# A change to a kernel

A Trainium2 kernel in raw Bass. Each change is traced through the code before it is run; then its result is given, and at the end why.

## The inputs

The reference program's inputs, by name, type and shape:

~~~text
r_dense_features: float32 [2048, 128]
ids: int32 [2048, 26]
tbl_0: float32 [1250, 128]
tbl_1: float32 [125000, 128]
tbl_2: float32 [1000, 128]
tbl_3: float32 [1000, 128]
tbl_4: float32 [12500, 128]
tbl_5: float32 [1000, 128]
tbl_6: float32 [12500, 128]
tbl_7: float32 [1000, 128]
tbl_8: float32 [1250, 128]
tbl_9: float32 [1000, 128]
tbl_10: float32 [1250, 128]
tbl_11: float32 [1250, 128]
tbl_12: float32 [1250, 128]
tbl_13: float32 [1000, 128]
tbl_14: float32 [1250, 128]
tbl_15: float32 [1250, 128]
tbl_16: float32 [1250, 128]
tbl_17: float32 [1000, 128]
tbl_18: float32 [1000, 128]
tbl_19: float32 [1000, 128]
tbl_20: float32 [12500, 128]
tbl_21: float32 [1000, 128]
tbl_22: float32 [1000, 128]
tbl_23: float32 [1250, 128]
tbl_24: float32 [1250, 128]
tbl_25: float32 [12500, 128]
W_top1: float32 [607, 512]
b_top1: float32 [512]
W_top2: float32 [512, 256]
b_top2: float32 [256]
W_top3: float32 [256, 1]
~~~

## The kernel

This version passes the check below.

~~~python
from contextlib import ExitStack
import concourse.bass as bass
from concourse import mybir
P = 128
Q = 32
F32 = mybir.dt.float32
F32R = mybir.dt.float32r
I32 = mybir.dt.int32
ACT = mybir.ActivationFunctionType
ALU = mybir.AluOpType
PICKED = (2, 3, 17, 18, 19, 21)
def runs(fields):
    out = []
    for at, f in enumerate(fields):
        if out and out[-1][1] + out[-1][2] == f:
            out[-1][2] += 1
        else:
            out.append([at, f, 1])
    return out
def part(n, places, i):
    return range(n * i // places, n * (i + 1) // places)
def dlrm_tower(nc, dense, ids, ids_t, tables, w_top1, b_top1, w_top2, b_top2, w_top3, out):
    B, D = dense.shape
    F = len(tables)
    NF = F + 1
    H1, H2 = w_top1.shape[1], w_top2.shape[1]
    U = 4
    BS = U * P
    BLOCKS = B // BS
    NG = 4
    NCOL = 28
    CH = NCOL // 4
    UG = 8
    UNITS = P // (NG * UG)
    N1, N2 = H1 // P, H2 // P
    turned = [f for f in range(NF) if f not in PICKED]
    TG = 4
    TGROUPS = -(-len(turned) // TG)
    NT = TGROUPS * U // 2
    NP = len(PICKED)
    V = tables[PICKED[0]].shape[0]
    VC = 8
    VP = V // VC
    RING = 4
    LOOKS = NP * VC
    TILE_LOOKS = LOOKS // 2 // U
    TILE_PLACES = 2 + UNITS
    LAYER_LOOKS = LOOKS - U * TILE_LOOKS
    L1_PLACES = 3
    LAYER_PLACES = 1 + N1 * L1_PLACES + 1 + N1 + 1
    assert all(tables[f].shape[0] == V for f in PICKED) and V == VC * VP and VP <= P and VC % RING == 0
    assert D == P and F < NCOL <= Q and B == BLOCKS * BS and TGROUPS * U % 2 == 0 and BLOCKS > 1
    with ExitStack() as ctx:
        def sb(name, shape, dt=F32):
            return ctx.enter_context(nc.sbuf_tensor(name, shape, dt))
        def psum(name, shape):
            return ctx.enter_context(nc.psum_tensor(name, shape, F32))
        def sem(name):
            return ctx.enter_context(nc.semaphore(name))
        ident = sb("ident", [P, P])
        ids_sb = sb("ids_sb", [P, B // P, F], I32)
        ids_now = sb("ids_now", [P, U, F], I32)
        rows = sb("rows", [P, U, len(turned), D])
        xt = sb("xt", [P, P, Q])
        looked = sb("looked", [P, 2, NP, BS])
        raw = sb("raw", [VP, 2, VC, D])
        tbl_hi = sb("tbl_hi", [VP, 2, VC, D], F32R)
        tbl_lo = sb("tbl_lo", [VP, 2, VC, D], F32R)
        ids_row = sb("ids_row", [P, 2, BS], I32)
        onehot = sb("onehot", [VP, RING, BS], F32R)
        row_no = sb("row_no", [P, VC])
        feat = sb("feat", [P, CH, P])
        feat_hi = sb("feat_hi", [P, CH, BS], F32R)
        feat_lo = sb("feat_lo", [P, CH, BS], F32R)
        x_hi = sb("x_hi", [P, BS], F32R)
        x_lo = sb("x_lo", [P, BS], F32R)
        w1_hi = sb("w1_hi", [P, CH, H1], F32R)
        w1_lo = sb("w1_lo", [P, CH, H1], F32R)
        w1x_hi = sb("w1x_hi", [P, H1], F32R)
        w1x_lo = sb("w1x_lo", [P, H1], F32R)
        w2 = sb("w2", [P, N1, H2])
        w3 = sb("w3", [P, N2])
        b1 = sb("b1", [P, N1])
        b2 = sb("b2", [P, N2])
        h1 = sb("h1", [P, N1, BS])
        h2 = sb("h2", [P, N2, BS])
        y = sb("y", [1, BS])
        late = U - 2
        assert 2 * len(turned) * D >= (CH + 2) * H1
        w1_raw = rows[:, late:U].rearrange("p u f d -> p (u f d)")[:, 0:(CH + 2) * H1]\
            .rearrange("p (c n) -> p c n", n=H1)
        ps_t = [psum(f"ps_t{i}", [P, TG * P]) for i in range(2)]
        ps_g = [psum(f"ps_g{i}", [P, UG, P]) for i in range(2)]
        ps_m, ps_l = psum("ps_m", [P, BS]), psum("ps_l", [P, BS])
        ident_zero, ident_ready = sem("ident_zero"), sem("ident_ready")
        row_no_ready = sem("row_no_ready")
        pads_ready = sem("pads_ready")
        w1_zero, w1_loaded, wx_loaded = sem("w1_zero"), sem("w1_loaded"), sem("wx_loaded")
        wx_summed, w1_hi_ready, w1_lo_ready = sem("wx_summed"), sem("w1_hi_ready"), sem("w1_lo_ready")
        wr_loaded = sem("wr_loaded")
        ids_loaded, ids_copied = sem("ids_loaded"), sem("ids_copied")
        tiles_begun = sem("tiles_begun")
        dense_loaded = [sem(f"dense_loaded{u}") for u in range(U)]
        gathered = [sem(f"gathered{u}") for u in range(U)]
        slot_free = sem("slot_free")
        raw_loaded = [sem(f"raw_loaded{i}") for i in range(2)]
        hi_ready, lo_ready = sem("hi_ready"), sem("lo_ready")
        onehot_ready = sem("onehot_ready")
        onehot_begun = sem("onehot_begun")
        l_ready, l_free = sem("l_ready"), sem("l_free")
        m_ready, m_free = sem("m_ready"), sem("m_free")
        filled = sem("filled")
        t_ready = [sem(f"t_ready{i}") for i in range(2)]
        t_free = [sem(f"t_free{i}") for i in range(2)]
        g_ready = sem("g_ready")
        g_free = [sem(f"g_free{i}") for i in range(2)]
        f_hi_ready, f_lo_ready = sem("f_hi_ready"), sem("f_lo_ready")
        y_stored = sem("y_stored")
        block = ctx.enter_context(nc.Block())
        def pair_row(a, b):
            return D + F + a * (F - 1) - a * (a - 1) // 2 + b - a - 1
        def before(k):
            return 2 if k >= 2 else k + NP - max(x for x in range(NP) if x % 2 == k % 2)
        def turns_done(i, s, u):
            return NT * s + len(range(i, TGROUPS * (u + 1), 2)) + 1
        def tile_looks(u, i):
            return [u * TILE_LOOKS + x for x in part(TILE_LOOKS, TILE_PLACES, i)]
        def layer_looks(i):
            return [U * TILE_LOOKS + x for x in part(LAYER_LOOKS, LAYER_PLACES, i)]
        @block.gpsimd
        def _(pool):
            pool.wait_ge(ident_zero, 1)
            nc.gpsimd.affine_select(out=ident[:, :], in_=ident[:, :], compare_op=ALU.not_equal, fill=1.0,
                                    base=0, pattern=[[-1, P]], channel_multiplier=1).then_inc(ident_ready, 1)
            nc.gpsimd.iota(row_no[:, :], pattern=[[1, VC]], base=0, channel_multiplier=VC,
                           allow_small_or_imprecise_dtypes=True).then_inc(row_no_ready, 1)
            pool.wait_ge(ids_loaded, 16)
            with pool.Fori(0, BLOCKS) as s:
                for u in range(U):
                    pool.wait_ge(slot_free, U * s + u + 1)
                    nc.gpsimd.tensor_copy(ids_now[:, u, :], ids_sb[:, U * s + u, :]).then_inc(ids_copied, 1)
                    pool.wait_ge(ids_copied, U * s + u + 1)
                    pool.sem_inc(tiles_begun, 1)
                    for at, f in enumerate(turned[:-1]):
                        pool.indirect_dma_start(
                            rows[:, u, at, :], None, tables[f],
                            bass.IndirectOffsetOnAxis(ids_now[:, u, f:f + 1], 0)).then_inc(gathered[u], 16)
        @block.sync
        def _(sp):
            def load_lookup(blk, k, first=False):
                b, f = k % 2, PICKED[k]
                if not (first and k < 2):
                    sp.wait_ge(onehot_ready, VC * (NP * blk + k - before(k) + 1))
                src = tables[f].rearrange("(p c) d -> p c d", c=VC)
                most = VP // 16 * 16
                sp.dma_start(raw[0:most, b], src[0:most]).then_inc(raw_loaded[b], 16)
                sp.dma_start(raw[most:VP, b], src[most:VP]).then_inc(raw_loaded[b], 16)
                sp.dma_start(ids_row[:, b, :], ids_t[f:f + 1, bass.ds(blk * BS, BS)].broadcast_to([P, BS]))\
                    .then_inc(raw_loaded[b], 16)
            sp.dma_start(ids_sb[:, :, :], ids.rearrange("(t p) f -> p t f", p=P)).then_inc(ids_loaded, 16)
            for k in range(NP):
                load_lookup(0, k, first=True)
            with sp.Fori(0, BLOCKS - 1) as s:
                for k in range(NP):
                    load_lookup(s + 1, k)
            sp.wait_ge(y_stored, 16 * (BLOCKS + 1))
        def move_transposed(eng, copy, parity, s, u, groups):
            for k in groups:
                m = TGROUPS * u + k
                if m % 2 != parity:
                    continue
                group = turned[TG * k:TG * k + TG]
                eng.wait_ge(t_ready[parity], NT * s + m // 2 + 1)
                for at, f, n in runs(group):
                    last = copy(xt[:, :, f:f + n],
                                ps_t[parity][:, at * P:(at + n) * P].rearrange("p (f b) -> p b f", f=n))
                last.then_inc(t_free[parity], 1)
        def move_gram(eng, copy, mine, quads, s, u, v):
            eng.wait_ge(g_ready, UNITS * (U * s + u) + v + 1)
            for q in quads:
                for j in range(4):
                    src = ps_g[v % 2][Q * q:Q * q + Q, :, q * NCOL:(q + 1) * NCOL]\
                        .rearrange("p i (c j) -> p j i c", j=4)[:, j]
                    b = v * NG * UG + q
                    dst = feat[Q * j:Q * j + Q, :, b:b + NG * (UG - 1) + 1:NG].rearrange("p c i -> p i c")
                    last = copy(dst, src)
            last.then_inc(g_free[mine], 1)
        @block.vector
        def _(dve):
            def move_looked(blk, k):
                dve.wait_ge(l_ready, NP * blk + k + 1)
                nc.vector.tensor_copy(looked[:, blk % 2, k, :], ps_l[:, :]).then_inc(l_free, 1)
            def make_onehots(blk, chunks):
                for x in chunks:
                    k, c = divmod(x, VC)
                    b = k % 2
                    if c == 0:
                        dve.wait_ge(hi_ready, NP * blk + k + 1)
                        nc.vector.tensor_tensor(tbl_lo[:, b], raw[:, b], tbl_hi[:, b].bitcast(F32),
                                                ALU.subtract).then_inc(lo_ready, 1)
                    dve.wait_ge(onehot_begun, LOOKS * blk + x + 1)
                    nc.vector.tensor_tensor(onehot[:, c % RING, :], ids_row[0:VP, b, :],
                                            row_no[0:VP, c:c + 1].broadcast_to([VP, BS]),
                                            ALU.is_equal).then_inc(onehot_ready, 1)
                    if c == 0 and k > 0:
                        move_looked(blk, k - 1)
            def block_steps(s, look):
                for u in range(U):
                    half = TGROUPS // 2
                    if look:
                        make_onehots(s + 1, tile_looks(u, 0))
                    move_transposed(dve, nc.vector.tensor_copy, 0, s, u, range(half))
                    if look:
                        make_onehots(s + 1, tile_looks(u, 1))
                    move_transposed(dve, nc.vector.tensor_copy, 0, s, u, range(half, TGROUPS))
                    dve.wait_ge(t_free[1], turns_done(1, s, u))
                    bs = slice(u * P, (u + 1) * P)
                    nc.vector.tensor_tensor(x_lo[:, bs], xt[:, :, F], x_hi[:, bs].bitcast(F32), ALU.subtract)
                    for v in range(UNITS):
                        if look:
                            make_onehots(s + 1, tile_looks(u, 2 + v))
                        move_gram(dve, nc.vector.tensor_copy, 0, (0, 1), s, u, v)
                    dve.wait_ge(f_hi_ready, U * s + u + 1)
                    nc.vector.tensor_tensor(feat_lo[:, :, bs], feat[:, :, :], feat_hi[:, :, bs].bitcast(F32),
                                            ALU.subtract).then_inc(f_lo_ready, 1)
                if look:
                    for i in range(LAYER_PLACES):
                        make_onehots(s + 1, layer_looks(i))
                    move_looked(s + 1, NP - 1)
                else:
                    for k, (dst, bias) in enumerate([(h1[:, 1], b1[:, 1:2]), (h1[:, 3], b1[:, 3:4]),
                                                     (h2[:, 1], b2[:, 1:2])]):
                        dve.wait_ge(l_ready, NP * BLOCKS + k + 1)
                        nc.vector.tensor_scalar(dst, ps_l[:, :], bias, 0.0, ALU.add, ALU.max)\
                            .then_inc(l_free, 1)
            nc.vector.memset(ident[:, :], 0.0).then_inc(ident_zero, 1)
            dve.sem_inc(slot_free, late)
            dve.sem_inc(t_free[0], 1)
            dve.sem_inc(g_free[0], 2)
            dve.sem_inc(l_free, 1)
            dve.sem_inc(onehot_begun, RING - 1)
            nc.vector.memset(w1_raw[:, 0:CH, :], 0.0).then_inc(w1_zero, 1)
            nc.vector.memset(xt[:, :, NF:Q], 0.0).then_inc(pads_ready, 1)
            dve.wait_ge(row_no_ready, 1)
            make_onehots(0, range(LOOKS // 2))
            dve.wait_ge(wx_loaded, 32)
            nc.vector.tensor_tensor(w1_raw[:, CH, :], w1_raw[:, CH, :], w1_raw[:, CH + 1, :], ALU.add)\
                .then_inc(wx_summed, 1)
            dve.wait_ge(w1_hi_ready, 2)
            nc.vector.tensor_tensor(w1_lo[:, :, :], w1_raw[:, 0:CH, :], w1_hi[:, :, :].bitcast(F32),
                                    ALU.subtract).then_inc(w1_lo_ready, 1)
            nc.vector.tensor_tensor(w1x_lo[:, :], w1_raw[:, CH, :], w1x_hi[:, :].bitcast(F32), ALU.subtract)\
                .then_inc(w1_lo_ready, 1)
            dve.wait_ge(w1_lo_ready, 2)
            dve.sem_inc(slot_free, U - late)
            make_onehots(0, range(LOOKS // 2, LOOKS))
            move_looked(0, NP - 1)
            dve.wait_ge(wr_loaded, 16 * (N1 + N2 + N2 + 1))
            with dve.Fori(0, BLOCKS - 1) as s:
                block_steps(s, True)
            block_steps(BLOCKS - 1, False)
        @block.scalar
        def _(act):
            def split_table(blk, k, first=False):
                b = k % 2
                act.wait_ge(raw_loaded[b], 48 * (len(range(b, NP, 2)) * blk + k // 2 + 1))
                if not (first and k < 2):
                    act.wait_ge(l_ready, NP * blk + k - before(k) + 1)
                nc.scalar.copy(tbl_hi[:, b], raw[:, b]).then_inc(hi_ready, 1)
            def split_tables(blk, chunks, first=False):
                for x in chunks:
                    if x % VC == VC // 2 and x // VC + 1 < NP:
                        split_table(blk, x // VC + 1, first)
            def load_dense(s, u):
                act.dma_start(rows[:, u, len(turned) - 1, :], dense[bass.ds(s * BS + u * P, P), :])\
                    .then_inc(dense_loaded[u], 16)
            def block_steps(s, look):
                if look:
                    split_table(s + 1, 0)
                for u in range(U):
                    bs = slice(u * P, (u + 1) * P)
                    for i in range(2):
                        if look:
                            split_tables(s + 1, tile_looks(u, i))
                    move_transposed(act, nc.scalar.copy, 1, s, u, range(TGROUPS - 2))
                    act.wait_ge(l_free, NP * (s + 1) + 1)
                    for at, f, n in runs(PICKED):
                        last = nc.scalar.copy(xt[:, :, f:f + n],
                                              looked[:, s % 2, at:at + n, bs].rearrange("p f b -> p b f"))
                    last.then_inc(filled, 1)
                    m = TGROUPS * (u + 1) - 1
                    at = len(turned) - 1 - TG * (TGROUPS - 1)
                    act.wait_ge(t_ready[m % 2], NT * s + m // 2 + 1)
                    nc.scalar.copy(x_hi[:, bs], ps_t[m % 2][:, at * P:(at + 1) * P])
                    move_transposed(act, nc.scalar.copy, 1, s, u, range(TGROUPS - 2, TGROUPS))
                    for v in range(UNITS):
                        if look:
                            split_tables(s + 1, tile_looks(u, 2 + v))
                        if v == 0:
                            if u > 0:
                                act.wait_ge(f_lo_ready, U * s + u)
                            elif not look:
                                act.wait_ge(f_lo_ready, U * s)
                        move_gram(act, nc.scalar.copy, 1, (2, 3), s, u, v)
                    for i in range(2):
                        act.wait_ge(g_free[i], UNITS * (U * s + u + 1) + 2)
                    nc.scalar.copy(feat_hi[:, :, bs], feat[:, :, :]).then_inc(f_hi_ready, 1)
                    if look:
                        load_dense(s + 1, u)
                outs = [(h1[:, n], b1[:, n:n + 1]) for n in range(N1)] + [(h2[:, n], b2[:, n:n + 1])
                                                                        for n in range(N2)]
                done = (N1 + N2 + 1) * s
                place = 0
                if look:
                    split_tables(s + 1, layer_looks(0))
                    place = 1
                for k, (dst, bias) in enumerate(outs):
                    if not look and k % 2:
                        continue
                    if look:
                        n = L1_PLACES if k < N1 else N1 // N2
                        if k == N1:
                            n += 1
                        for i in range(n):
                            split_tables(s + 1, layer_looks(place + i))
                        place += n
                    done = done + 1
                    act.wait_ge(m_ready, done)
                    nc.scalar.activation(dst, ps_m[:, :], ACT.Relu, bias=bias).then_inc(m_free, 1)
                if look:
                    split_tables(s + 1, layer_looks(place))
                    assert place + 1 == LAYER_PLACES
                act.wait_ge(m_ready, done + 1)
                act.wait_ge(y_stored, 16 * (s + 1))
                nc.scalar.copy(y[:, :], ps_m[0:1, :]).then_inc(m_free, 1)
                act.wait_ge(m_free, done + 2)
                act.dma_start(out[bass.ds(s * BS, BS), :].rearrange("b o -> o b"), y[:, :]).then_inc(y_stored, 16)
            act.sem_inc(t_free[1], 1)
            act.sem_inc(g_free[1], 2)
            act.sem_inc(m_free, 1)
            act.sem_inc(y_stored, 16)
            for u in range(late):
                load_dense(0, u)
            split_table(0, 0, first=True)
            act.dma_start(w1_raw[:, CH, :], w_top1[0:D, :]).then_inc(wx_loaded, 16)
            act.dma_start(w1_raw[:, CH + 1, :], w_top1[w_top1.shape[0] - D:, :]).then_inc(wx_loaded, 16)
            act.wait_ge(w1_zero, 1)
            for a in range(F - 1):
                c, j = a // 4, a % 4
                act.dma_start(w1_raw[Q * j + a + 1:Q * j + F, c, :],
                              w_top1[pair_row(a, a + 1):pair_row(a, F - 1) + 1, :]).then_inc(w1_loaded, 16)
            for j in range(4):
                n = len(range(j, F, 4))
                act.dma_start(w1_raw[Q * j + F:Q * j + F + 1, 0:n, :],
                              w_top1[D + j:D + F:4, :].unsqueeze(0)).then_inc(w1_loaded, 16)
            act.dma_start(w2[:, :, :], w_top2.rearrange("(k p) n -> p k n", p=P)).then_inc(wr_loaded, 16)
            for k in range(N2):
                act.dma_start(w3[:, k:k + 1], w_top3[k * P:(k + 1) * P, :]).then_inc(wr_loaded, 16)
            for k in range(N1):
                act.dma_start(b1[:, k:k + 1], b_top1[k * P:(k + 1) * P].unsqueeze(1)).then_inc(wr_loaded, 16)
            for k in range(N2):
                act.dma_start(b2[:, k:k + 1], b_top2[k * P:(k + 1) * P].unsqueeze(1)).then_inc(wr_loaded, 16)
            split_tables(0, range(LOOKS // 2), first=True)
            act.wait_ge(w1_loaded, 16 * (F - 1 + 4))
            nc.scalar.copy(w1_hi[:, :, :], w1_raw[:, 0:CH, :]).then_inc(w1_hi_ready, 1)
            act.wait_ge(wx_summed, 1)
            nc.scalar.copy(w1x_hi[:, :], w1_raw[:, CH, :]).then_inc(w1_hi_ready, 1)
            split_tables(0, range(LOOKS // 2, LOOKS), first=True)
            act.wait_ge(w1_lo_ready, 2)
            for u in range(late, U):
                load_dense(0, u)
            act.wait_ge(wr_loaded, 16 * (N1 + N2 + N2 + 1))
            with act.Fori(0, BLOCKS - 1) as s:
                block_steps(s, True)
            block_steps(BLOCKS - 1, False)
        @block.tensor
        def _(pe):
            def look_up(blk, chunks):
                for x in chunks:
                    k, c = divmod(x, VC)
                    b = k % 2
                    if c == 0:
                        pe.wait_ge(l_free, NP * blk + k + 1)
                        pe.wait_ge(lo_ready, NP * blk + k + 1)
                    pe.wait_ge(onehot_ready, LOOKS * blk + x + 1)
                    nc.tensor.matmul(ps_l[:, :], tbl_hi[:, b, c, :], onehot[:, c % RING, :],
                                     start=(c == 0), stop=False).then_inc(onehot_begun, 1)
                    last = nc.tensor.matmul(ps_l[:, :], tbl_lo[:, b, c, :], onehot[:, c % RING, :],
                                            start=False, stop=(c == VC - 1))
                    if c == VC - 1:
                        last.then_inc(l_ready, 1)
            def block_steps(s, look):
                for u in range(U):
                    pe.wait_ge(dense_loaded[u], 16 * (s + 1))
                    pe.wait_ge(gathered[u], 16 * (len(turned) - 1) * (s + 1))
                    for k in range(TGROUPS):
                        m = TGROUPS * u + k
                        pe.wait_ge(t_free[m % 2], NT * s + m // 2 + 1)
                        for i in range(min(TG, len(turned) - TG * k)):
                            last = nc.tensor.transpose(ps_t[m % 2][:, i * P:(i + 1) * P],
                                                       rows[:, u, TG * k + i, :], ident[:, :])
                        last.then_inc(t_ready[m % 2], 1)
                        if look and k == TGROUPS // 2 - 1:
                            look_up(s + 1, tile_looks(u, 0))
                    if look:
                        look_up(s + 1, tile_looks(u, 1))
                    for i in range(2):
                        pe.wait_ge(t_free[i], turns_done(i, s, u))
                    pe.wait_ge(filled, U * s + u + 1)
                    for v in range(UNITS):
                        for i in range(2):
                            pe.wait_ge(g_free[i], UNITS * (U * s + u) + v + 1)
                        for i in range(UG):
                            b = (v * UG + i) * NG
                            last = nc.tensor.matmul(ps_g[v % 2][:, i, 0:NG * NCOL], xt[:, b:b + NG, :],
                                                    xt[:, b:b + NG, 0:NCOL], start=True, stop=True)
                            if v == 0 and i == 0:
                                last.then_inc(slot_free, 1)
                        last.then_inc(g_ready, 1)
                        if look:
                            look_up(s + 1, tile_looks(u, 2 + v))
                place = 0
                count = [0, 0]
                def layer_place():
                    nonlocal place
                    if look:
                        look_up(s + 1, layer_looks(place))
                    place += 1
                def bank(k):
                    if look or k % 2 == 0:
                        pe.wait_ge(m_free, (N1 + N2 + 1) * s + count[0] + 1)
                        count[0] += 1
                        return ps_m, m_ready
                    pe.wait_ge(l_free, NP * BLOCKS + count[1] + 1)
                    count[1] += 1
                    return ps_l, l_ready
                def results_read():
                    pe.wait_ge(m_free, (N1 + N2 + 1) * s + count[0] + 1)
                    if not look:
                        pe.wait_ge(l_free, NP * BLOCKS + count[1] + 1)
                layer_place()
                pe.wait_ge(f_hi_ready, U * (s + 1))
                for n in range(N1):
                    ps, ready = bank(n)
                    ns = slice(n * P, (n + 1) * P)
                    passes = [(w1x_hi[:, ns], x_hi[:, :]), (w1x_lo[:, ns], x_hi[:, :]), (w1x_hi[:, ns], x_lo[:, :])]
                    for c in range(CH):
                        passes += [(w1_hi[:, c, ns], feat_hi[:, c, :]), (w1_lo[:, c, ns], feat_hi[:, c, :])]
                    first_lo = len(passes)
                    passes += [(w1_hi[:, c, ns], feat_lo[:, c, :]) for c in range(CH)]
                    for i, (w, a) in enumerate(passes):
                        if n == 0 and i == first_lo:
                            pe.wait_ge(f_lo_ready, U * (s + 1))
                        last = nc.tensor.matmul(ps[:, :], w, a, start=(i == 0), stop=(i == len(passes) - 1))
                        if i == len(passes) - 1:
                            last.then_inc(ready, 1)
                        if (i + 1) % (len(passes) // L1_PLACES) == 0:
                            layer_place()
                layer_place()
                results_read()
                for n in range(N2):
                    ps, ready = bank(N1 + n)
                    for k in range(N1):
                        last = nc.tensor.matmul(ps[:, :], w2[:, k, n * P:(n + 1) * P], h1[:, k, :],
                                                start=(k == 0), stop=(k == N1 - 1))
                        if k == N1 - 1:
                            last.then_inc(ready, 1)
                        if k % N2 == N2 - 1:
                            layer_place()
                for _ in range(LAYER_PLACES - place):
                    layer_place()
                results_read()
                ps, ready = bank(N1 + N2)
                for k in range(N2):
                    last = nc.tensor.matmul(ps[0:1, :], w3[:, k:k + 1], h2[:, k, :],
                                            start=(k == 0), stop=(k == N2 - 1))
                last.then_inc(ready, 1)
            look_up(0, range(LOOKS))
            pe.wait_ge(ident_ready, 1)
            pe.wait_ge(pads_ready, 1)
            pe.wait_ge(w1_lo_ready, 2)
            pe.wait_ge(wr_loaded, 16 * (N1 + N2 + N2 + 1))
            with pe.Fori(0, BLOCKS - 1) as s:
                block_steps(s, True)
            block_steps(BLOCKS - 1, False)
_TABLES = 26
_INS = (["r_dense_features", "ids"] + [f"tbl_{f}" for f in range(_TABLES)]
        + ["W_top1", "b_top1", "W_top2", "b_top2", "W_top3"])
def kernel(**inputs):
    import numpy as np
    import concourse.bacc as bacc
    from concourse.bass_utils import run_bass_kernel_spmd
    nc = bacc.Bacc("TRN2", target_bir_lowering=False, num_devices=1)
    given = {name: np.ascontiguousarray(inputs[name]) for name in _INS}
    given["ids_t"] = np.ascontiguousarray(given["ids"].T)
    arrays, ap = {}, {}
    for name, a in given.items():
        arrays[f"in_{name}"] = a
        ap[name] = nc.dram_tensor(f"in_{name}", a.shape, mybir.dt.from_np(a.dtype), kind="ExternalInput").ap()
    out = nc.dram_tensor("out_y", (given["ids"].shape[0], 1), F32, kind="ExternalOutput").ap()
    dlrm_tower(nc, ap["r_dense_features"], ap["ids"], ap["ids_t"], [ap[f"tbl_{f}"] for f in range(_TABLES)],
               ap["W_top1"], ap["b_top1"], ap["W_top2"], ap["b_top2"], ap["W_top3"], out)
    r = run_bass_kernel_spmd(nc, [arrays], core_ids=[0])
    return r.results[0]["out_y"]
~~~

## The check

Each version is built for the chip and then run in the instruction-level simulator with its race detector on. The run must end, and the outputs must be finite and agree with the reference within bounds. A version can fail by a data race, a semaphore race, a deadlock, NaN or inf, wrong values, a read of memory that it has not written, or a refusal by the build. The simulator fills memory that was never written with NaN and refuses most reads of bytes that still belong to an earlier tile.

## Change 1, to the kernel above

~~~diff
--- before.py
+++ after.py
@@ -43,7 +43,7 @@
     VP = V // VC
     RING = 4
     LOOKS = NP * VC
-    TILE_LOOKS = LOOKS // 2 // U
+    TILE_LOOKS = 4
     TILE_PLACES = 2 + UNITS
     LAYER_LOOKS = LOOKS - U * TILE_LOOKS
     L1_PLACES = 3
@@ -205,14 +205,21 @@
                     if c == 0 and k > 0:
                         move_looked(blk, k - 1)
             def block_steps(s, look):
+                def split_feat(u):
+                    dve.wait_ge(f_hi_ready, U * s + u + 1)
+                    nc.vector.tensor_tensor(feat_lo[:, :, u * P:(u + 1) * P], feat[:, :, :],
+                                            feat_hi[:, :, u * P:(u + 1) * P].bitcast(F32),
+                                            ALU.subtract).then_inc(f_lo_ready, 1)
                 for u in range(U):
-                    half = TGROUPS // 2
+                    move_transposed(dve, nc.vector.tensor_copy, 0, s, u, range(2))
                     if look:
                         make_onehots(s + 1, tile_looks(u, 0))
-                    move_transposed(dve, nc.vector.tensor_copy, 0, s, u, range(half))
+                    move_transposed(dve, nc.vector.tensor_copy, 0, s, u, range(2, 4))
                     if look:
                         make_onehots(s + 1, tile_looks(u, 1))
-                    move_transposed(dve, nc.vector.tensor_copy, 0, s, u, range(half, TGROUPS))
+                    move_transposed(dve, nc.vector.tensor_copy, 0, s, u, range(4, TGROUPS))
+                    if u > 0:
+                        split_feat(u - 1)
                     dve.wait_ge(t_free[1], turns_done(1, s, u))
                     bs = slice(u * P, (u + 1) * P)
                     nc.vector.tensor_tensor(x_lo[:, bs], xt[:, :, F], x_hi[:, bs].bitcast(F32), ALU.subtract)
@@ -220,11 +227,11 @@
                         if look:
                             make_onehots(s + 1, tile_looks(u, 2 + v))
                         move_gram(dve, nc.vector.tensor_copy, 0, (0, 1), s, u, v)
-                    dve.wait_ge(f_hi_ready, U * s + u + 1)
-                    nc.vector.tensor_tensor(feat_lo[:, :, bs], feat[:, :, :], feat_hi[:, :, bs].bitcast(F32),
-                                            ALU.subtract).then_inc(f_lo_ready, 1)
                 if look:
-                    for i in range(LAYER_PLACES):
+                    make_onehots(s + 1, layer_looks(0))
+                split_feat(U - 1)
+                if look:
+                    for i in range(1, LAYER_PLACES):
                         make_onehots(s + 1, layer_looks(i))
                     move_looked(s + 1, NP - 1)
                 else:
@@ -275,6 +282,10 @@
                 act.dma_start(rows[:, u, len(turned) - 1, :], dense[bass.ds(s * BS + u * P, P), :])\
                     .then_inc(dense_loaded[u], 16)
             def block_steps(s, look):
+                def split_feat(u):
+                    for i in range(2):
+                        act.wait_ge(g_free[i], UNITS * (U * s + u + 1) + 2)
+                    nc.scalar.copy(feat_hi[:, :, u * P:(u + 1) * P], feat[:, :, :]).then_inc(f_hi_ready, 1)
                 if look:
                     split_table(s + 1, 0)
                 for u in range(U):
@@ -282,7 +293,10 @@
                     for i in range(2):
                         if look:
                             split_tables(s + 1, tile_looks(u, i))
-                    move_transposed(act, nc.scalar.copy, 1, s, u, range(TGROUPS - 2))
+                    move_transposed(act, nc.scalar.copy, 1, s, u, range(2))
+                    if u > 0:
+                        split_feat(u - 1)
+                    move_transposed(act, nc.scalar.copy, 1, s, u, range(2, TGROUPS - 2))
                     act.wait_ge(l_free, NP * (s + 1) + 1)
                     for at, f, n in runs(PICKED):
                         last = nc.scalar.copy(xt[:, :, f:f + n],
@@ -302,11 +316,9 @@
                             elif not look:
                                 act.wait_ge(f_lo_ready, U * s)
                         move_gram(act, nc.scalar.copy, 1, (2, 3), s, u, v)
-                    for i in range(2):
-                        act.wait_ge(g_free[i], UNITS * (U * s + u + 1) + 2)
-                    nc.scalar.copy(feat_hi[:, :, bs], feat[:, :, :]).then_inc(f_hi_ready, 1)
                     if look:
                         load_dense(s + 1, u)
+                split_feat(U - 1)
                 outs = [(h1[:, n], b1[:, n:n + 1]) for n in range(N1)] + [(h2[:, n], b2[:, n:n + 1])
                                                                         for n in range(N2)]
                 done = (N1 + N2 + 1) * s
~~~

### Trace

1. The diff, hunk by hunk.
- Hunk 1: `TILE_LOOKS` goes from 6 to 4, so `LAYER_LOOKS` goes from 24 to 32. It moves chunk indices on DVE, ACT and PE.
- Hunk 2 (DVE): new `split_feat`; `move_transposed` is cut into three ranges; `make_onehots` places 0 and 1 now come after groups 0 and 2; `split_feat(u-1)` comes after group 4. Touches `feat`, `feat_hi`, `feat_lo`, `ps_t[0]`, `t_ready`, `t_free`, `f_hi_ready`, `f_lo_ready`, `onehot`.
- Hunk 3 (DVE): the tile-end `feat_lo` step is removed; `split_feat(3)` comes after `layer_looks(0)`.
- Hunk 4 (ACT): new `split_feat` with the `g_free` waits.
- Hunk 5 (ACT): `split_feat(u-1)` comes after group 1.
- Hunk 6 (ACT): the tile-end `g_free` waits and `feat_hi` copy are removed, so `load_dense` directly follows `move_gram`; `split_feat(3)` comes after the loop.

2. Constants. F=26, NF=27, `turned` has 21 fields, TGROUPS=6, NT=12, UNITS=4, TILE_PLACES=6, LOOKS=48. The kernel names h1[:,3] and h2[:,1], which gives N1=4, N2=2, LAYER_PLACES=19. m=6u+k, so DVE moves groups 0, 2, 4 and ACT moves 1, 3, 5. No space, shape or operand type changes.

3. Chunk places. `part(4,6,i)` gives {}, {0}, {1}, {}, {2}, {3}. Tile u therefore makes chunk 4u at place 1, 4u+1 at v=0, 4u+2 at v=2, 4u+3 at v=3. `layer_looks(0)` is {16}, `layer_looks(1)` is {17,18}, and the last place ends at 47. All 48 chunks appear once, in order, on each engine.

4. Can the tile loop deadlock? DVE's chunk 4u follows group 2 and needs `onehot_begun` ≥ 48·blk+4u+1, with 3 preset, so PE chunk 4u−3, issued in the previous tile. DVE then moves group 4, which PE issues after `t_free[0]` from group 2. PE looks up 4u after group 5, which needs ACT's group 3.
ACT reaches group 3 after `split_feat(u-1)`, which waits `g_free[i]` ≥ 4(4s+u)+2; both engines gave those counts in tile u−1. DVE's `split_feat(u-1)` waits `f_hi_ready` ≥ 4s+u, which ACT raises after group 1. ACT's wait `f_lo_ready` ≥ 4s+u at v=0 is raised by DVE before its gram moves. The chain has no cycle.

5. Table splits. `split_tables` fires at x%8==4: x=4 (tile 1, table 1), x=12 (tile 3, table 2). At x=12 ACT waits `l_ready` ≥ 6·blk+1, from PE chunk 7 at tile 1, v=3. It also waits `raw_loaded[0]`, whose SP load waits `onehot_ready` ≥ 48·blk+8, chunk 7 again. DVE at x=8 (tile 2) needs `hi_ready` for table 1, split in tile 1, and `move_looked(0)` needs the same `l_ready`. Every count is already available.

6. Layer phase. ACT runs `split_feat(3)` first, raising `f_hi_ready` to 4(s+1). DVE makes chunk 16 (needs table 2, and `l_ready` from chunk 15 in tile 3), then `split_feat(3)`. PE looks up 16, waits `f_hi_ready`, runs 8 of 24 passes, and looks up 17, 18, which DVE makes after `split_feat(3)`. At pass 17 PE waits `f_lo_ready` ≥ 4(s+1), already raised.
ACT places before each relu: n=0 covers places 1–3, chunks 17–21, split at 20 needing `l_ready` from chunk 15. n=1 covers 22–26. n=2 covers 27–31, split at 28 needing chunk 23, which PE issues inside n=1 after relu 0. n=3 covers 32–36, split at 36 needing chunk 31, which PE issues at the end of n=2 after relu 1. Table 5 is first needed at x=40, place 15 or later by `layer_looks(14)`={39,40}: place 14, after `results_read`. Progress holds.

7. `feat` reads and writes. ACT's read waits both `g_free` counts, covering DVE's and its own writes. DVE's read follows `f_hi_ready`, which follows those. Is `feat` overwritten by tile u before tile u−1 is read? ACT waits `f_lo_ready` ≥ 4s+u for u>0. DVE's `move_gram` writes follow its own `split_feat` on its queue, a write after a read.
The Trainium skill, "PSUM — Partial Sum Buffer", states that the VectorE and ScalarE queues are strict FIFO. Between the two lie `dve.wait_ge(t_free[1], …)`, the `x_lo` op and the `g_ready` wait, but none waits on `f_lo_ready`. At v=0 `g_ready` depends on `filled` and `t_free`, not on `f_lo_ready`: DVE's last `t_free[0]` increment (group 4) now precedes `split_feat`. Before the change the `feat_lo` op preceded the next tile's group 0 copies, whose `t_free[0]` increments PE waited on before raising `g_ready`. That chain is gone. The only order left is program order on DVE. The printed lines rely on such an order elsewhere: `make_onehots` writes `tbl_lo` and `onehot` under semaphores, and `x_lo` carries no increment and is covered by later DVE increments, which assumes in-order completion on DVE. The Trainium skill, "VectorE: DVE Perf Modes", warns of a same-engine read after a write; of a write after a read the Trainium skill does not say. This remains a possible data race.

8. Tile 0 of a look block. ACT writes `feat` at v=0 with no `f_lo_ready` wait. DVE's `split_feat(3)` of block s−1 precedes its `move_looked(s,5)`, and `act.wait_ge(l_free, NP * (s + 1) + 1)` waits for that increment. This line closes it.

9. `load_dense` lost the `g_free` waits and the copy before it. It writes `rows[:, u, 20]`, read by PE's group 5 transpose. `act.wait_ge(t_ready[1], 12s+m//2+1)` precedes it on ACT's sequencer and marks that transpose complete. For u=2,3 `w1_raw` was read before `w1_lo_ready` ≥ 2. Is the `dense_loaded[u]` increment ordered after PE's wait for 16(s+1)? PE passed that wait before the transposes that raised `t_ready`, so it is.

10. `x_hi` and `x_lo`. DVE reads `x_hi` after `t_free[1]` from ACT's group 5 copy, unchanged. `x_lo` reads `xt[:, :, F]`, written by ACT's group 5, under the same wait. PE reads `x_lo` at pass 2 of n=0 after `f_hi_ready` ≥ 4(s+1), which follows `g_free[0]` from DVE moves issued after the tile 3 `x_lo` op. `xt[:, :, 26]` is rewritten by ACT's next group 5, after PE passed `g_free[0]` counts from later DVE moves.

11. `feat_hi` and `feat_lo` are rewritten for block s after PE's reads in block s−1. Tile 0's split follows `g_free` of block s, which follows `g_ready` from matmuls issued after those reads; matmuls complete in program order. `ps_t` banks keep their parity: ACT alone reads bank 1, DVE bank 0. The last block (no look) has `f_lo_ready` waits 4s, 4s+1, 4s+2, 4s+3, each raised before DVE's gram moves.

12. Weighing. No deadlock, count mismatch or unwritten read was found, and values are unchanged by the reordering. The riskiest new access is DVE's `move_gram` write to `feat` after its own `split_feat` read; it is closed only by DVE's in-order queue, with the `x_lo` op and the `g_ready` wait in between. ACT's write is closed by `act.wait_ge(f_lo_ready, U * s + u)`. The forecast is a pass, with a data race at step 7 as the main alternative.

Verdict before the run: it passes the check (chance of passing: 62 in 100).

### Result

The version failed with a data race.

~~~text
RaceCondition: Single-core race (core 0)
WRITE(feat) without proper synchronization with prior op READ(feat) which is DVE instruction #114, but this WRITE is only synchronized with DVE instructions through #113.
Prior Instruction I-719 : DVE TensorTensor wait:S[f_hi_ready]>=R[DVE_tmp_716] out=[dt.float32r@feat_lo_set:[[3584, 128], [512, 7], [1, 128]]] in=[dt.float32@feat_set:[[896, 128], [1, 896]], dt.float32@feat_hi_set:[[3584, 128], [512, 7], [1, 128]]] op=AluOpType.subtract  update:S[f_lo_ready]++1
Current Instruction I-733 : DVE TensorCopy wait:S[g_ready]>=R[DVE_tmp_730] out=[dt.float32@feat_set:[[896, 32], [4, 8], [128, 7]]] in=[dt.float32@ps_g0_set:[[1024, 32], [128, 8], [4, 7]]] 
~~~

## Trying a fix

Step 7 found it: I-719, DVE #114, is the `feat_lo` subtract reading `feat`; I-733 is the `move_gram` write, covered only through #113. DVE must wait for `f_lo_ready` ≥ `U * s + u` before its gram moves; tile 0 is already covered through PE.

~~~diff
--- before.py
+++ after.py
@@ -224,4 +224,6 @@
                     bs = slice(u * P, (u + 1) * P)
                     nc.vector.tensor_tensor(x_lo[:, bs], xt[:, :, F], x_hi[:, bs].bitcast(F32), ALU.subtract)
+                    if u > 0:
+                        dve.wait_ge(f_lo_ready, U * s + u)
                     for v in range(UNITS):
                         if look:
~~~

For u > 0 the wait counts exactly the increment of `split_feat(u - 1)`, issued earlier on DVE, so it orders the `feat` read before the writes and cannot close a cycle. Tile 0 is ordered by PE's wait for `f_lo_ready` ≥ `U * (s + 1)` before the next `g_ready`. No count changes. The remaining risk is a second race in the regrouped steps that the first report hid; the other moved accesses have waits, so a pass is likely. Chance of passing: 90 in 100.

The patched version passed the check.

The pass confirms that `dve.wait_ge(f_lo_ready, U * s + u)` cures the fault in the simulator and that no second fault was behind it; the patched version was not run on a chip. The change is kept whole. Chunk 4u+1's `make_onehots` at v = 0 also stands behind the wait. Placing it directly before `move_gram` at v = 0 would free that chunk.

## Why change 1 failed

The deciding rule comes from the message: program order on DVE does not count, and a write after a read on DVE needs a semaphore chain from the read or from a later DVE compute instruction, or an explicit drain between them.

In the passing kernel the `feat_lo` op preceded the next tile's group 0, 2 and 4 copies, so their `t_free[0]` increments covered it. That chain survives for u = 0.

Harm on a chip is not settled. The Trainium skill, "VectorE: DVE Perf Modes", measures stale data for a read after a write on one engine and finds that one intervening op removes it. The `x_lo` op intervenes here, but this pair is a write after a read.

The trace in hindsight. Step 7 named the pair and the lost chain ("That chain is gone"), then called it only "a possible data race". Step 12 accepted it as "closed only by DVE's in-order queue". Step 7 left open whether queue order counts as synchronisation, and the forecast of step 12 assumed, unchecked, that it does.

Step 7's support was false: "The printed lines rely on such an order elsewhere". Its examples all pass through a semaphore. `x_lo` does use in-order completion on DVE, as step 7 says, but only together with later `g_free[0]` increments that are waited on; no such increment covers the `feat` read. The code shows the opposite habit in a same-engine wait: in `split_feat`, ACT waits on `g_free[1]`, raised by its own `move_gram` copies, before it reads `feat`. With no chain on any schedule, the report was certain.

Step 7 also omitted `make_onehots` at v = 0; its `onehot_begun` wait reaches only PE chunk 4u−2 and covers nothing. In step 6, "place 15 or later" is wrong; place 14 is right, and it still comes after `results_read`. The patched version's pass agrees with the trace's finding of no deadlock and no count mismatch.

To carry over. When a change moves a read later in one engine's queue, check that the same engine's next write to that buffer still waits on a semaphore chain that starts at the read or at a later compute instruction of that engine, or that an explicit drain stands between them. If the move puts a DVE compute instruction's read after the last increment that feeds the chain, the next write is by a DVE compute instruction that does not itself read the buffer, as `move_gram`'s copy here, and no other wait or explicit drain orders the two, the race detector reports it whatever the queue order.
